# Gated cross-attention and feed-forward layer with quantised activations and ternary weights

A Trainium2 kernel in raw Bass, and a series of changes to it. Each change is traced through the code, then its result is given.

The layer runs five stages one after another: query projection, key and value projection, attention, mixing with the output projection, and the feed-forward part. Each stage opens a block with one instruction stream per engine, and `pipelined` runs most streams as integer edge rounds around a `Fori` loop, so that the parts of a step lag one another by fixed numbers of steps. Buffers are reused by index, and within a block counting semaphores alone order the engines: a producer mostly increments by 1, or by 16 for a DMA, and a consumer mostly waits for a count computed from the tile number. In `feed_forward`, a round handles `GRP` = 4 of the 16 row tiles at three depths: the first product for group `G`, the normalisation for group `G - 1`, and the turns and second product for group `G - 2`. Intermediate queries, key parts and values pass through internal DRAM tensors, and each stage waits for its stores before it ends.

## The inputs

The reference program's inputs, by name, type and shape:

~~~text
x: float32 [4, 512, 512]
ctx_2048: float32 [4, 1024, 512]
g_xattn: float32 [1]
g_ffn: float32 [1]
L0_xattn_Wq: float32 [512, 512]
L0_xattn_bq: float32 [512]
L0_xattn_Wkv: float32 [512, 1024]
L0_xattn_bkv: float32 [1024]
L0_xattn_Wp: float32 [512, 512]
L0_xattn_bp: float32 [512]
L0_ffn_w1: float32 [2048, 512]
L0_ffn_b1: float32 [2048]
L0_ffn_ln_g: float32 [2048]
L0_ffn_ln_b: float32 [2048]
L0_ffn_w2: float32 [512, 2048]
L0_ffn_b2: float32 [512]
~~~

## The kernel

This version passes the check below. Parts that the changes do not touch are left out, as marked.

~~~python
from contextlib import ExitStack
import numpy as np
import concourse.bass as bass
from concourse import mybir
F32 = mybir.dt.float32
BF16 = mybir.dt.bfloat16
FP16 = mybir.dt.float16
ALU = mybir.AluOpType
ACT = mybir.ActivationFunctionType
AX_X = mybir.AxisListType.X
RADD = bass.bass_isa.ReduceOp.add
RMAX = bass.bass_isa.ReduceOp.max
P = 128
C = 512
CT = C // P
H = 16
D = C // H
ROWS = 4 * 512
KEYS = 4 * 1024
QT = ROWS // P
KT = KEYS // P
INNER = 2048
IT = INNER // P
EPS = 1e-5
QK_SCALE = float(np.float32(1.0) / np.float32(np.sqrt(D)))
ROUND = 1.5 * 2.0 ** 23
UP16 = 1024.0
UP16S = 1536.0
UNITS = H * QT
CHUNK = 1024
NCH = KEYS // CHUNK
STEPS = UNITS * NCH
BLK = CHUNK // P
def ds(start, size):
    return bass.ds(start, size)
def after(eng, sem, value):
    if not isinstance(value, int) or value > 0:
        eng.wait_ge(sem, value)
def pipelined(eng, total, unroll, lag, step):
    edge = -(-lag // unroll)
    for r in range(edge):
        for s in range(unroll):
            step(r * unroll + s, s)
    with eng.Fori(edge * unroll, total - unroll + 1, unroll) as g:
        for s in range(unroll):
            step(g + s, s)
# ... lines 47 to 49 left out
def live(g, total):
    return not isinstance(g, int) or 0 <= g < total
def unit_of(g):
    return g >> 2 if isinstance(g, int) else (g >> 2) & (UNITS - 1)
def heads(ap):
    return ap.rearrange("p (h d) -> p h d", d=D)
def per_head(ap):
    return ap.unsqueeze(2).to_broadcast([P, H, D])
class Core:
    def __init__(self, nc, stack, stage):
        self.nc, self.stack, self.stage = nc, stack, stage
    def sb(self, name, shape, dt):
        return self.stack.enter_context(self.nc.sbuf_tensor(f"{self.stage}_{name}", shape, dt))
    def ps(self, name, shape, dt):
        return self.stack.enter_context(self.nc.psum_tensor(f"{self.stage}_{name}", shape, dt))
    def sem(self, name):
        return self.stack.enter_context(self.nc.semaphore(f"{self.stage}_{name}"))
def keep_alloc(c):
    return {
        "ident32": c.sb("ident32", [P, P], F32),
        "identb": c.sb("identb", [P, P], BF16),
# ... lines 71 to 79 left out
def project_queries(nc, t, kept, next_loads):
    with ExitStack() as stack:
# ... lines 82 to 89 left out
        q_int = [c.sb(f"q_int{i}", [P, C], BF16) for i in range(2)]
        q_stage = c.sb("q_stage", [P, H // 4, ROWS], BF16)
        small = c.sb("small", [P, 3, H], F32)
        stats = c.sb("stats", [P, 6], F32)
        mv = c.sb("mv", [P, 2, 2], F32)
        sd = c.sb("sd", [P, 2], F32)
        rstd = c.sb("rstd", [P, 2], F32)
        eps = c.sb("eps", [P, 1], F32)
        w_in = [[c.sb(f"w{w}_in{i}", [P, C], F32) for i in range(2)] for w in (1, 2)]
        w_abs = [c.sb(f"w_abs{i}", [P, C], BF16) for i in range(2)]
        sums = c.sb("sums", [P, 2, QT], F32)
        total = c.sb("total", [P, 2], F32)
        total_all = c.sb("total_all", [P, 2], F32)
        ps_in = [c.ps(f"ps_in{i}", [P, CT, P], F32) for i in range(2)]
        ps_q = [c.ps(f"ps_q{i}", [P, C], F32) for i in range(2)]
        ps_t = [c.ps(f"ps_t{i}", [P, CT, P], BF16) for i in range(2)]
        q_weights_in = c.sem("q_weights_in")
        x_loaded = [c.sem(f"x_loaded{i}") for i in range(2)]
        w_loaded = [c.sem(f"w_loaded{i}") for i in range(2)]
        w_summed = c.sem("w_summed")
        q_stored = c.sem("q_stored")
        last_q_stored = c.sem("last_q_stored")
        const = c.sem("const")
        ident_math = c.sem("ident_math")
        stats_ready = c.sem("stats_ready")
        rstd_ready = c.sem("rstd_ready")
        var_ready = c.sem("var_ready")
        sd_ready = c.sem("sd_ready")
        xn_ready = c.sem("xn_ready")
        x_turned = c.sem("x_turned")
        x_kept = c.sem("x_kept")
        q_ready = c.sem("q_ready")
        q_math = c.sem("q_math")
        qint_ready = c.sem("qint_ready")
        q_turned = c.sem("q_turned")
        q_kept = c.sem("q_kept")
        total_ready = c.sem("total_ready")
        total_all_ready = c.sem("total_all_ready")
        w_math = c.sem("w_math")
        x_tiles = t["x"].rearrange("b (i p) c -> p (b i) c", p=P)
        w_pieces = [t["L0_ffn_w1"].rearrange("(i p) c -> p i c", p=P),
                    t["L0_ffn_w2"].rearrange("o (j c) -> (o j) c", c=C).rearrange("(i p) c -> p i c", p=P)]
        QPER = 6
        def store_queries(eng, i, stored):
            eng.wait_ge(q_kept, (i + 1) * QT // 4)
            part = slice(i * ROWS // 4, (i + 1) * ROWS // 4)
            for g in range(H // 4):
                eng.dma_start(t["q_ints"][4 * g:4 * g + 4, :, part].rearrange("h d r -> (h d) r"),
                              q_stage[:, g, part]).then_inc(stored, 16)
        with nc.Block() as block:
            @block.sync
            def _(sp):
                for i in range(2):
                    sp.dma_start(x_in[i][:, :], x_tiles[:, i, :]).then_inc(x_loaded[i], 16)
                sp.dma_start(wq[:, :, :], t["L0_xattn_Wq"].rearrange("(k p) n -> p k n", p=P)).then_inc(q_weights_in, 16)
                sp.dma_start(bq[:, :], t["L0_xattn_bq"].partition_broadcast(P)).then_inc(q_weights_in, 16)
                for i in range(2):
                    for w in range(2):
                        sp.dma_start(w_in[w][i][:, :], w_pieces[w][:, i, :]).then_inc(w_loaded[i], 16)
                with sp.Fori(2, QT - 1, 2) as g:
                    for s in range(2):
                        sp.wait_ge(xn_ready, g + (s - 1))
                        sp.dma_start(x_in[s][:, :], x_tiles[:, ds(g + s, 1), :]).then_inc(x_loaded[s], 16)
                        sp.wait_ge(w_summed, 2 * (g + (s - 1)))
                        for w in range(2):
                            sp.dma_start(w_in[w][s][:, :], w_pieces[w][:, ds(g + s, 1), :]).then_inc(w_loaded[s], 16)
                for buffer, source, sem in next_loads:
                    sp.dma_start(buffer, source).then_inc(sem, 16)
                store_queries(sp, 3, last_q_stored)
                sp.wait_ge(q_stored, 16 * 3 * (H // 4))
                sp.wait_ge(last_q_stored, 16 * (H // 4))
            @block.tensor
            def _(pe):
                pe.wait_ge(const, 1)
                pe.wait_ge(q_weights_in, 32)
                def step(g, s):
                    if live(g - 1, QT):
                        r = (s - 1) % 2
                        after(pe, xn_ready, g)
                        after(pe, x_kept, g - 2)
                        for k in range(CT):
                            last = pe.transpose(ps_in[r][:, k, :], norm[r][:, k * P:(k + 1) * P], kept["ident32"][:, :])
                        last.then_inc(x_turned, 1)
                    if live(g - 2, QT):
                        after(pe, x_kept, g - 1)
                        after(pe, q_math, QPER * (g - 4) + 1)
                        for k in range(CT):
                            last = pe.matmul(ps_q[s][:, :], inT[s][:, k, :], wq[:, k, :], start=(k == 0), stop=(k == CT - 1))
                        last.then_inc(q_ready, 1)
                    if live(g - 4, QT):
                        after(pe, qint_ready, g - 3)
                        after(pe, q_kept, g - 5)
                        for k in range(CT):
                            last = pe.transpose(ps_t[s][:, k, :], q_int[s][:, k * P:(k + 1) * P], kept["identb"][:, :])
                        last.then_inc(q_turned, 1)
                pipelined(pe, QT, 2, 6, step)
            @block.scalar
            def _(act):
                act.wait_ge(const, 2)
                def step(g, s):
# ... lines 190 to 204 left out
                                           accum_out=sums[:, w, ds(g, 1)]).then_inc(w_summed, 1)
                    if live(g - 5, QT):
                        r = (s - 5) % 2
                        after(act, q_turned, g - 4)
                        act.copy(q_stage[:, :, ds((g - 5) * P, P)], ps_t[r][:, 0:CT, :]).then_inc(q_kept, 1)
                pipelined(act, QT, 2, 6, step)
            @block.gpsimd
            def _(pool):
                pool.memset(kept["ident32"][:, :], 0.0).then_inc(ident_math, 1)
                pool.wait_ge(ident_math, 1)
                pool.affine_select(out=kept["ident32"][:, :], in_=kept["ident32"][:, :], compare_op=ALU.not_equal,
                                   fill=1.0, base=0, pattern=[[-1, P]], channel_multiplier=1).then_inc(ident_math, 1)
                pool.wait_ge(ident_math, 2)
                pool.tensor_copy(kept["identb"][:, :], kept["ident32"][:, :])
                pool.tensor_copy(kept["ident16"][:, :], kept["ident32"][:, :]).then_inc(const, 1)
                for i in range(3):
                    store_queries(pool, i, q_stored)
                pool.wait_ge(total_ready, 1)
                pool.partition_all_reduce(total_all[:, :], total[:, :], P, RADD).then_inc(total_all_ready, 1)
            @block.vector
            def _(dve):
                dve.wait_ge(const, 1)
                dve.memset(eps[:, :], EPS).then_inc(const, 1)
                sq_tiles = kept["sq"][:, :].rearrange("p (h i) -> p h i", i=QT)
                def step(g, s):
                    if live(g, QT):
                        dve.wait_ge(x_loaded[s], 8 * (g - s) + 16)
                        after(dve, var_ready, g)
                        after(dve, xn_ready, g - 1)
                        dve.bn_stats(stats[:, :], x_in[s][:, :]).then_inc(stats_ready, 1)
                    if live(g - 1, QT):
                        after(dve, sd_ready, g)
# ... lines 237 to 239 left out
                    if live(g, QT):
                        if isinstance(g, int) and g == 0:
                            dve.wait_ge(stats_ready, 1)
                        dve.bn_aggr(mv[:, s, :], stats[:, :]).then_inc(var_ready, 1)
# ... lines 244 to 280 left out
def tiles_and_pieces(t):
    return (t["ctx_2048"].rearrange("b (i p) c -> p (b i) c", p=P),
            t["L0_ffn_w1"].rearrange("(i p) c -> p i c", p=P),
            t["L0_ffn_w2"].rearrange("(i p) (j c) -> p i j c", p=P, c=C))
def project_keys_values(nc, t, kept, wkv, bkv, weights_in, ctx_in, ctx_loaded, w_in, w_loaded):
    with ExitStack() as stack:
# ... lines 287 to 299 left out
        GRP = 8
# ... lines 301 to 331 left out
        UNROLL = 8
        NPER = 9
        with nc.Block() as block:
            @block.sync
            def _(sp):
                def step(g, s):
                    if live(g, KT) and live(g - 2, KT):
                        after(sp, ctx_turned, g - 1)
                        sp.dma_start(ctx_in[s % 2][:, :], ctx_tiles[:, ds(g, 1), :]).then_inc(ctx_loaded[s % 2], 16)
                        piece = w2_pieces[:, ds((g - s) >> 3, 1), s // 2, :] if s % 2 else w1_pieces[:, ds(g >> 1, 1), :]
                        after(sp, tern_ready, g - 1)
                        sp.dma_start(w_in[s % 2][:, :], piece).then_inc(w_loaded[s % 2], 16)
                    if s % 2 and live(g - 4, KT):
                        after(sp, parts_kept, 2 * (g - 3))
                        sp.dma_start(t["k_parts"][:, :, ds((g - 5) * P, 2 * P)].rearrange("h p r -> p h r"),
                                     k_stage[(s - 4) % 4 // 2][:, :, :]).then_inc(k_stored[(s - 4) % 4 // 2], 16)
                pipelined(sp, KT, UNROLL, 5, step)
                for i in range(KT // GRP):
                    sp.wait_ge(v_int_ready, (i + 1) * GRP)
                    sp.dma_start(t["v_ints"][:, :, i * GRP * D:(i + 1) * GRP * D].rearrange("h p k -> p h k"),
                                 v_int[i % 2][:, :, :, :].rearrange("p h k d -> p h (k d)")).then_inc(v_stored[i % 2], 16)
                for i in range(2):
                    sp.wait_ge(k_stored[i], 16 * KT // 4)
                    sp.wait_ge(v_stored[i], 16 * KT // GRP // 2)
            @block.tensor
            def _(pe):
                pe.wait_ge(weights_in, 32)
                def step(g, s):
# ... lines 360 to 371 left out
                    if live(g - 1, KT):
                        r = (s - 1) % 2
                        after(pe, ctx_kept, g)
                        after(pe, kv_math, NPER * (g - 2) + 1 if live(g - 2, KT) else 0)
                        for k in range(CT):
                            last = pe.matmul(ps_k[:, :], inT[r][:, k, :], wkv[:, k, 0:C], start=(k == 0), stop=(k == CT - 1))
                        last.then_inc(k_ready, 1)
                        after(pe, kv_math, NPER * (g - 2) + 4 if live(g - 2, KT) else 0)
                        for k in range(CT):
                            last = pe.matmul(ps_v[:, :], inT[r][:, k, :], wkv[:, k, C:2 * C], start=(k == 0), stop=(k == CT - 1))
# ... lines 382 to 424 left out
            def _(pool):
                def step(g, s):
                    if live(g - 2, KT):
                        r = (s - 2) % 2
                        after(pool, hi_ready, g - 1)
                        after(pool, parts_ready, g - 3)
                        pool.tensor_tensor(heads(rest[r][:, :]), heads(kq[r][:, :]), parts[r][:, :, 0, :],
                                           ALU.subtract).then_inc(rest_ready, 1)
                        after(pool, mid_ready, g - 1)
                        pool.tensor_tensor(parts[r][:, :, 2, :], heads(rest[r][:, :]), parts[r][:, :, 1, :],
                                           ALU.subtract).then_inc(parts_ready, 1)
                pipelined(pool, KT, UNROLL, 4, step)
                pool.wait_ge(v_mag, 1)
                pool.partition_all_reduce(v_top[:, :], v_max[:, :], P, RMAX).then_inc(v_max_all, 1)
                pool.wait_ge(v_math, 3)
                for i in range(KT // GRP // 2, KT // GRP):
                    block_ = v_raw[:, i * GRP:(i + 1) * GRP, :]
                    pool.tensor_tensor(block_, block_, v_inv[:, :].unsqueeze(1).to_broadcast([P, GRP, C]), ALU.mult).then_inc(v_norm, 1)
# ... lines 443 to 503 left out
def attend(nc, t, kept, o_sum, den):
    with ExitStack() as stack:
# ... lines 506 to 539 left out
        PER_HEAD = QT * NCH
        X_LAG, T_LAG, E_LAG, V_LAG, O_LAG = 1, 7, 8, 9, 13
        UNROLL = 16
        BY_ACT = (1, 3, 5, 7, 9, 11, 14)
        def kept_inc(r):
            mine = [i for i in range(UNROLL) if (i in BY_ACT) == (r in BY_ACT)]
            return 1 if r != mine[-1] else UNROLL - len(mine) + 1
        def wait_kept(eng, g, r):
            done = sum(kept_inc(i) for i in range(r + 1) if (i in BY_ACT) == (r in BY_ACT))
            after(eng, kept_act if r in BY_ACT else kept_dve, g + (done - r))
        with nc.Block() as block:
            @block.sync
            def _(sp):
                def load(h, s):
                    after(sp, scores_ready, PER_HEAD * (h - 1) + 1 if not isinstance(h, int) or h else 0)
                    sp.dma_start(k_head[:, s * KEYS:(s + 1) * KEYS],
                                 t["k_parts"][ds(h, 1), :, :].rearrange("a p r -> p (a r)")).then_inc(head_loaded, 16)
                    for part in range(3):
                        sp.dma_start(q_head[part * D:(part + 1) * D, s * ROWS:(s + 1) * ROWS],
                                     t["q_ints"][ds(h, 1), :, :].rearrange("a p r -> p (a r)")).then_inc(head_loaded, 16)
                def load_values(h, u):
                    after(sp, pv_ready, NCH * (h * QT - 1 + u))
                    sp.dma_start(v_unit[u][:, :], t["v_ints"][ds(h, 1), :, :].rearrange("a p k -> p (a k)")).then_inc(v_loaded[u], 16)
                load(0, 0)
                load_values(0, 0)
                sp.dma_start(v_unit[1][:, :], t["v_ints"][0, :, :]).then_inc(v_loaded[1], 16)
                load(1, 1)
                with sp.Fori(1, H - 2, 2) as h:
                    for s in range(2):
                        load(h + (s + 1), s)
                        for u in range(2):
                            load_values(h + s, u)
                for u in range(2):
                    load_values(H - 1, u)
# ... lines 574 to 640 left out
            def _(act):
                def step(g, s):
                    r = (s - E_LAG) % UNROLL
                    if r in BY_ACT and live(g - E_LAG, STEPS):
                        after(act, turned_ready, g - E_LAG + 1)
                        act.activation(probsT[r % 4][:, :, :], turned[r % 2][:, :, :], ACT.Copy,
                                       bias=-UP16).then_inc(kept_act, kept_inc(r))
                    if live(g - X_LAG, STEPS):
                        r = (s - X_LAG) % 8
                        u = r // NCH
                        after(act, scaled_ready, g - X_LAG + 1)
                        after(act, upped_ready, g - X_LAG - 7)
                        act.activation(expo[u][:, (r % NCH) * CHUNK:(r % NCH + 1) * CHUNK], scaled[r % 4][:, :], ACT.Exp,
                                       bias=bias[:, r:r + 1], scale=-1.0, accum_out=sums[:, r:r + 1]).then_inc(exp_ready, 1)
                        if r % NCH == NCH - 1:
                            act.wait_ge(row_ready, ((g - X_LAG) >> 2) + 1)
                            act.activation(fac[:, u * NCH:(u + 1) * NCH], bias[:, u * NCH:(u + 1) * NCH], ACT.Exp,
                                           bias=bias_row[:, u:u + 1], scale=-1.0).then_inc(fac_ready, 1)
                pipelined(act, STEPS, UNROLL, O_LAG, step)
            @block.gpsimd
            def _(pool):
                pool.wait_ge(const, 1)
                def step(unit, u):
                    if not live(unit, UNITS):
                        return
                    part = slice(u * NCH, (u + 1) * NCH)
                    pool.wait_ge(fac_ready, unit + 1)
                    after(pool, upped_ready, NCH * (unit - 1))
                    pool.tensor_tensor(fac255[:, part], fac[:, part], c255[:, :], ALU.mult).then_inc(fac255_ready, 1)
                    pool.wait_ge(fac255_ready, unit + 1)
                    after(pool, turned_ready, NCH * (unit - 1))
                    pool.tensor_tensor(den_parts[:, ds(unit * NCH, NCH)], sums[:, part], fac[:, part], ALU.mult).then_inc(den_ready, 1)
                    for j in range(NCH):
                        pool.tensor_scalar(upped[u][:, j * CHUNK:(j + 1) * CHUNK], expo[u][:, j * CHUNK:(j + 1) * CHUNK],
                                           fac255[:, u * NCH + j:u * NCH + j + 1], UP16, ALU.mult, ALU.add).then_inc(upped_ready, 1)
                pipelined(pool, UNITS, 2, 2, step)
def mix(nc, t, kept, o_sum, den, ints_T, step_1, next_loads):
    with ExitStack() as stack:
        c = Core(nc, stack, "mix")
        GRP = 4
# ... lines 681 to 728 left out
        RPER = 9
        N_LAG = GRP + 2
        x_tiles = t["x"].rearrange("b (i p) c -> p (b i) c", p=P)
        with nc.Block() as block:
            @block.sync
            def _(sp):
                sp.dma_start(wp[:, :, :], t["L0_xattn_Wp"].rearrange("(k p) n -> p k n", p=P)).then_inc(loaded, 16)
                sp.dma_start(bp[:, :], t["L0_xattn_bp"].partition_broadcast(P)).then_inc(loaded, 16)
                sp.dma_start(gate[:, :], t["g_xattn"].partition_broadcast(P)).then_inc(loaded, 16)
                for i in range(GRP):
                    sp.dma_start(x_in[i][:, :], x_tiles[:, i, :]).then_inc(x_loaded[i], 16)
                for buffer, source, sem in next_loads:
                    sp.dma_start(buffer, source).then_inc(sem, 16)
                with sp.Fori(GRP, QT - GRP + 1, GRP) as g:
                    for s in range(GRP):
                        sp.wait_ge(x_ready, g + (s - GRP + 1))
                        sp.dma_start(x_in[s][:, :], x_tiles[:, ds(g + s, 1), :]).then_inc(x_loaded[s], 16)
                for i in range(GRP):
                    sp.wait_ge(x_loaded[i], 16 * QT // GRP)
            @block.gpsimd
            def _(pool):
                pool.wait_ge(p_step_ready, 2)
                steps = p_step[:, 1, :].rearrange("p (h i) -> p h i", i=QT)
                def step(g, s):
                    if live(g, QT):
                        after(pool, out_ready, g - 1)
                        pool.tensor_tensor(heads(scaled[s % 2][:, :]), heads(o_sum[:, ds(g * C, C)]),
                                           steps[:, :, ds(g, 1)].to_broadcast([P, H, D]), ALU.mult).then_inc(scaled_ready, 1)
                        pool.wait_ge(scaled_ready, g + 1)
                        after(pool, out_turned, g - 1)
                        pool.tensor_tensor(out[s % 2][:, :], scaled[s % 2][:, :], kept["sv"][:, :], ALU.mult).then_inc(out_ready, 1)
                pipelined(pool, QT, GRP, GRP, step)
            @block.tensor
            def _(pe):
                pe.wait_ge(loaded, 48)
                def step(g, s):
                    if live(g, QT):
                        after(pe, out_kept, g - 1)
                        pe.wait_ge(out_ready, g + 1)
                        for k in range(CT):
                            last = pe.transpose(ps_in[s % 2][:, k, :], out[s % 2][:, k * P:(k + 1) * P], kept["ident32"][:, :])
                        last.then_inc(out_turned, 1)
                    if live(g - 1, QT):
                        r = (s - 1) % 2
                        after(pe, biased_ready, g - 2)
                        after(pe, out_kept, g)
                        for k in range(CT):
                            last = pe.matmul(ps_p[r][:, :], outT[r][:, k, :], wp[:, k, :], start=(k == 0), stop=(k == CT - 1))
                        last.then_inc(proj_ready, 1)
                    if live(g - N_LAG, QT):
                        after(pe, ints_kept, g - N_LAG - 1)
                        after(pe, upped_ready, g - N_LAG + 1)
                        for k in range(CT):
                            last = pe.transpose(ps_n[s % 2][:, k, :], upped[(s - N_LAG) % GRP][:, k * P:(k + 1) * P], kept["ident16"][:, :])
                        last.then_inc(ints_turned, 1)
                pipelined(pe, QT, GRP, N_LAG, step)
            @block.scalar
            def _(act):
# ... lines 787 to 789 left out
                def step(g, s):
# ... lines 791 to 798 left out
                    if live(g - 1, QT):
# ... lines 800 to 802 left out
                        act.activation(squares[i % 2][:, :], centred[i][:, :], ACT.Square, accum_out=dev[:, i:i + 1]).then_inc(dev_ready, 1)
                    if s == 0 and live(g - 1, QT):
                        act.wait_ge(dev_ready, g)
                        act.activation(sd[:, 0, :], dev[:, :], ACT.Sqrt, bias=eps[:, 0:1], scale=1.0 / C).then_inc(sd_ready, 1)
# ... lines 807 to 810 left out
            def _(dve):
# ... lines 812 to 816 left out
                def step(g, s):
                    if live(g, QT):
# ... lines 819 to 833 left out
                        dve.tensor_reduce(row[:, 0, s:s + 1], centred[s][:, :], AX_X, ALU.max,
                                          apply_absolute_value=True).then_inc(max_ready, 1)
                    if s == GRP - 1 and live(g, QT):
                        group = g >> 2
                        done = group * RPER
# ... lines 839 to 866 left out
def feed_forward(nc, t, kept, x1, ints_T, step_1, rows, loaded):
    with ExitStack() as stack:
        c = Core(nc, stack, "ffn")
        GRP = 4
        NG = QT // GRP
        NB = INNER // C
        b1, ln_g, ln_b, b2, gate = rows
        gate_tanh = c.sb("gate_tanh", [P, 1], F32)
        eps = c.sb("eps", [P, 1], F32)
        pre = [c.sb(f"pre{i}", [P, INNER], F32) for i in range(GRP)]
        act_out = [c.sb(f"act_out{i}", [P, INNER], F32) for i in range(GRP)]
        squares = c.sb("squares", [P, INNER], BF16)
        upped = [c.sb(f"upped{i}", [P, INNER], FP16) for i in range(2)]
# ... lines 880 to 894 left out
        ps_t = [c.ps(f"ps_t{i}", [P, IT // 2, P], FP16) for i in range(2)]
        ps_o = [c.ps(f"ps_o{i}", [P, C], F32) for i in range(2)]
        const = c.sem("const")
        gate_ready = c.sem("gate_ready")
        h_ready = c.sem("h_ready")
        pre_ready = c.sem("pre_ready")
        silu_ready = c.sem("silu_ready")
        gelu_ready = c.sem("gelu_ready")
        mean_ready = c.sem("mean_ready")
        dev_ready = c.sem("dev_ready")
        sd_ready = c.sem("sd_ready")
        rstd_ready = c.sem("rstd_ready")
        shift_ready = c.sem("shift_ready")
        norm_ready = c.sem("norm_ready")
        gain_ready = c.sem("gain_ready")
        y_ready = c.sem("y_ready")
        y_sq_ready = c.sem("y_sq_ready")
        y_max_ready = c.sem("y_max_ready")
        rms_ready = c.sem("rms_ready")
        row_math = c.sem("row_math")
        upped_ready = c.sem("upped_ready")
        ints_turned = c.sem("ints_turned")
        ints_kept = c.sem("ints_kept")
        out_ready = c.sem("out_ready")
        biased_ready = c.sem("biased_ready")
        result_ready = c.sem("result_ready")
        stored = [c.sem(f"stored{i}") for i in range(2)]
        RPER = 7
        out_tiles = t["out"].rearrange("b (i p) c -> p (b i) c", p=P)
        with nc.Block() as block:
            @block.sync
            def _(sp):
                with sp.Fori(0, QT - 1, 2) as g:
                    for s in range(2):
                        sp.wait_ge(result_ready, g + (s + 1))
                        sp.dma_start(out_tiles[:, ds(g + s, 1), :], x1[:, ds((g + s) * C, C)]).then_inc(stored[s], 16)
                for s in range(2):
                    sp.wait_ge(stored[s], 16 * QT // 2)
            @block.tensor
            def _(pe):
                def round_(G, _):
                    def first_product(i):
                        if live(G, NG):
                            tile = G * GRP + i
                            ints = pe.snap(tile * P) if not isinstance(tile, int) else tile * P
                            for j in range(NB):
                                after(pe, pre_ready, (tile - 1) * NB + (j + 1))
                                for k in range(CT):
                                    last = pe.matmul(ps_h[j][:, :], ints_T[:, k, ds(ints, P)], kept["w1T"][:, k, j * C:(j + 1) * C],
                                                     start=(k == 0), stop=(k == CT - 1))
                                last.then_inc(h_ready, 1)
                    def turn(i):
                        if live(G - 2, NG):
                            tile = (G - 2) * GRP + i
                            pe.wait_ge(upped_ready, tile + 1)
                            for half in range(2):
                                after(pe, ints_kept, 2 * tile - 1 + half)
                                for k in range(IT // 2):
                                    at = (half * (IT // 2) + k) * P
                                    last = pe.transpose(ps_t[half][:, k, :], upped[i % 2][:, at:at + P], kept["ident16"][:, :])
                                last.then_inc(ints_turned, 1)
                    def second_product(i):
                        if live(G - 2, NG):
                            tile = (G - 2) * GRP + i
                            pe.wait_ge(ints_kept, 2 * (tile + 1))
                            after(pe, biased_ready, tile - 1)
                            for k in range(IT):
                                last = pe.matmul(ps_o[i % 2][:, :], intsT2[i][:, k, :], kept["w2T"][:, k, :],
                                                 start=(k == 0), stop=(k == IT - 1))
                            last.then_inc(out_ready, 1)
                    if isinstance(G, int) and G > NG:
                        turn(0)
                        turn(1)
                        turn(2)
                        second_product(0)
                        turn(3)
                        for i in range(1, GRP):
                            second_product(i)
                        return
                    first_product(0)
                    turn(0)
                    turn(1)
                    first_product(1)
                    turn(2)
                    turn(3)
                    first_product(2)
                    first_product(3)
                    for i in range(GRP):
                        second_product(i)
                pipelined(pe, NG, 1, 3, round_)
            @block.scalar
            def _(act):
                act.wait_ge(loaded, 80)
                act.activation(gate_tanh[:, :], gate[:, :], ACT.Tanh).then_inc(gate_ready, 1)
                act.wait_ge(const, 2)
                def round_(G, _):
                    if live(G - 1, NG):
                        act.wait_ge(dev_ready, G * GRP)
                        act.activation(sd[:, :], dev[:, :], ACT.Sqrt, bias=eps[:, 0:1], scale=1.0 / INNER).then_inc(sd_ready, 1)
                    if live(G - 2, NG):
                        act.wait_ge(y_sq_ready, (G - 1) * GRP)
                        act.activation(rms[:, :], y_sq[:, :], ACT.Sqrt, bias=eps[:, 0:1], scale=1.0 / INNER).then_inc(rms_ready, 1)
                    if live(G - 1, NG):
                        for i in range(GRP):
                            act.wait_ge(shift_ready, G)
                            after(act, upped_ready, (G - 2) * GRP + (i + 1))
                            act.activation(act_out[i][:, :], pre[i][:, :], ACT.Identity, bias=shift[:, i:i + 1],
                                           scale=rstd[:, i:i + 1]).then_inc(norm_ready, 1)
                    if live(G, NG):
                        first = G * GRP
                        for i in range(GRP):
                            act.wait_ge(pre_ready, (first + i + 1) * NB)
                            act.activation(pre[i][:, :], pre[i][:, :], ACT.Silu).then_inc(silu_ready, 1)
                        for i in range(GRP):
                            act.wait_ge(silu_ready, first + i + 1)
                            act.activation(pre[i][:, :], pre[i][:, :], ACT.Gelu, accum_out=h_sum[:, i:i + 1]).then_inc(gelu_ready, 1)
                        for i in range(GRP):
                            after(act, dev_ready, first + i)
                            act.wait_ge(mean_ready, first + i + 1)
                            act.activation(squares[:, :], pre[i][:, :], ACT.Square, bias=mean_neg[:, i:i + 1],
                                           accum_out=dev[:, i:i + 1]).then_inc(dev_ready, 1)
                        act.wait_ge(dev_ready, first + GRP)
                    if live(G - 1, NG):
                        first = (G - 1) * GRP
                        for i in range(GRP):
                            after(act, y_sq_ready, first + i)
                            act.wait_ge(y_ready, first + i + 1)
                            act.activation(squares[:, :], act_out[i][:, :], ACT.Square, accum_out=y_sq[:, i:i + 1]).then_inc(y_sq_ready, 1)
                pipelined(act, NG, 1, 3, round_)
            @block.gpsimd
            def _(pool):
                pool.memset(inv_n[:, :], -1.0 / INNER).then_inc(const, 1)
                pool.wait_ge(const, 2)
                pool.wait_ge(loaded, 80)
                def round_(G, _):
                    if live(G - 1, NG):
                        pool.wait_ge(mean_ready, G * GRP)
                        pool.wait_ge(rstd_ready, G)
                        pool.tensor_tensor(shift[:, :], mean_neg[:, :], rstd[:, :], ALU.mult).then_inc(shift_ready, 1)
                        for i in range(GRP):
                            pool.wait_ge(norm_ready, (G - 1) * GRP + (i + 1))
                            pool.tensor_tensor(act_out[i][:, :], act_out[i][:, :], ln_g[:, :], ALU.mult).then_inc(gain_ready, 1)
                    if live(G, NG):
                        for i in range(GRP):
                            pool.wait_ge(gelu_ready, G * GRP + (i + 1))
                            pool.tensor_tensor(mean_neg[:, i:i + 1], h_sum[:, i:i + 1], inv_n[:, i:i + 1], ALU.mult).then_inc(mean_ready, 1)
                pipelined(pool, NG, 1, 3, round_)
            @block.vector
            def _(dve):
                dve.memset(eps[:, :], EPS).then_inc(const, 1)
                dve.wait_ge(loaded, 80)
                dve.wait_ge(gate_ready, 1)
                def round_(G, _):
                    if live(G - 1, NG):
                        dve.wait_ge(sd_ready, G)
                        dve.reciprocal(rstd[:, :], sd[:, :]).then_inc(rstd_ready, 1)
                    if live(G - 2, NG):
                        first = (G - 2) * GRP
                        done = (G - 2) * RPER
# ... lines 1054 to 1066 left out
                    def quantise(i):
                        if live(G - 2, NG):
                            tile = (G - 2) * GRP + i
                            after(dve, ints_turned, 2 * (tile - 1))
                            dve.tensor_scalar(upped[i % 2][:, :], act_out[i][:, :], row[:, 4, i:i + 1], UP16S,
                                              ALU.mult, ALU.add).then_inc(upped_ready, 1)
                    def keep(i):
                        if live(G - 2, NG):
                            tile = (G - 2) * GRP + i
                            after(dve, out_ready, tile - GRP + 1)
                            for half in range(2):
                                dve.wait_ge(ints_turned, 2 * tile + 1 + half)
                                dve.tensor_scalar(intsT2[i][:, half * (IT // 2):(half + 1) * (IT // 2), :], ps_t[half][:, :, :],
                                                  -UP16S, None, ALU.add).then_inc(ints_kept, 1)
                    def first_product(i):
                        if live(G, NG):
                            tile = G * GRP + i
                            at = dve.snap(tile) if not isinstance(tile, int) else tile
                            after(dve, norm_ready, tile - GRP + 1)
                            for j in range(NB):
                                dve.wait_ge(h_ready, tile * NB + (j + 1))
                                dve.scalar_tensor_tensor(pre[i][:, j * C:(j + 1) * C], ps_h[j][:, :], step_1[:, ds(at, 1)],
                                                         b1[:, j * C:(j + 1) * C], ALU.mult, ALU.add).then_inc(pre_ready, 1)
                    def offset(i):
                        if live(G - 1, NG):
                            tile = (G - 1) * GRP + i
                            dve.wait_ge(gain_ready, tile + 1)
                            dve.tensor_tensor(act_out[i][:, :], act_out[i][:, :], ln_b[:, :], ALU.add).then_inc(y_ready, 1)
                            dve.wait_ge(y_ready, tile + 1)
                            dve.tensor_reduce(y_max[:, i:i + 1], act_out[i][:, :], AX_X, ALU.max,
                                              apply_absolute_value=True).then_inc(y_max_ready, 1)
                    def second_product(i):
                        if live(G - 2, NG):
                            tile = (G - 2) * GRP + i
                            after(dve, result_ready, tile)
                            dve.wait_ge(out_ready, tile + 1)
                            dve.scalar_tensor_tensor(biased[:, :], ps_o[i % 2][:, :], step_2[:, i:i + 1], b2[:, :],
                                                     ALU.mult, ALU.add).then_inc(biased_ready, 1)
                            dve.wait_ge(biased_ready, tile + 1)
                            dve.scalar_tensor_tensor(x1[:, ds(tile * C, C)], biased[:, :], gate_tanh[:, 0:1], x1[:, ds(tile * C, C)],
                                                     ALU.mult, ALU.add).then_inc(result_ready, 1)
                    quantise(0)
# ... lines 1109 to 1119 left out
                    for i in range(GRP):
                        offset(i)
                        second_product(i)
                pipelined(dve, NG, 1, 3, round_)
def gated_layer(nc, x, ctx_2048, g_xattn, g_ffn, L0_xattn_Wq, L0_xattn_bq, L0_xattn_Wkv, L0_xattn_bkv, L0_xattn_Wp, L0_xattn_bp,
                L0_ffn_w1, L0_ffn_b1, L0_ffn_ln_g, L0_ffn_ln_b, L0_ffn_w2, L0_ffn_b2, out):
    t = {
# ... lines 1127 to 1131 left out
        "k_parts": nc.dram_tensor("k_parts", (H, 3 * D, KEYS), BF16, kind="Internal").ap(),
        "q_ints": nc.dram_tensor("q_ints", (H, D, ROWS), BF16, kind="Internal").ap(),
        "v_ints": nc.dram_tensor("v_ints", (H, P, KT * D), BF16, kind="Internal").ap(),
    }
    with ExitStack() as stack:
        c = Core(nc, stack, "layer")
        kept = keep_alloc(c)
        with ExitStack() as kv_stack:
# ... lines 1140 to 1153 left out
            project_keys_values(nc, t, kept, wkv, bkv, kv_loaded, ctx_in, ctx_loaded, w_in, w_loaded)
        o_sum = c.sb("o_sum", [P, ROWS // P * C], F32)
        den = c.sb("den", [P, UNITS], F32)
        attend(nc, t, kept, o_sum, den)
        ints_T = c.sb("ints_T", [P, CT, ROWS], BF16)
        step_1 = c.sb("step_1", [P, QT], F32)
        sources = (L0_ffn_b1, L0_ffn_ln_g, L0_ffn_ln_b, L0_ffn_b2, g_ffn)
        rows = [c.sb(name, [P, source.shape[0]], F32) for name, source in zip(("b1", "ln_g", "ln_b", "b2", "gate"), sources)]
        rows_loaded = c.sem("rows_loaded")
        mix(nc, t, kept, o_sum, den, ints_T, step_1,
            [(row[:, :], source.partition_broadcast(P), rows_loaded) for row, source in zip(rows, sources)])
        feed_forward(nc, t, kept, o_sum, ints_T, step_1, rows, rows_loaded)
_INS = ["x", "ctx_2048", "g_xattn", "g_ffn", "L0_xattn_Wq", "L0_xattn_bq", "L0_xattn_Wkv", "L0_xattn_bkv", "L0_xattn_Wp", "L0_xattn_bp",
        "L0_ffn_w1", "L0_ffn_b1", "L0_ffn_ln_g", "L0_ffn_ln_b", "L0_ffn_w2", "L0_ffn_b2"]
_OUTS = [((4, 512, C), "float32")]
def kernel(**inputs):
# ... lines 1170 to 1175 left out
    for name in _INS:
        a = _np.ascontiguousarray(inputs[name])
        arrays[f"in_{name}_dram"] = a
        args.append(nc.dram_tensor(f"in_{name}_dram", a.shape, _mybir.dt.from_np(a.dtype), kind="ExternalInput").ap())
    for i, (shape, dtype) in enumerate(_OUTS):
        dt = _mybir.dt.from_np(_np.dtype(dtype))
        args.append(nc.dram_tensor(f"out_{i}_dram", shape, dt, kind="ExternalOutput").ap())
    gated_layer(nc, *args)
    r = _run(nc, [arrays], core_ids=[0])
    return r.results[0]["out_0_dram"]
~~~

## The check

Each version is built for the chip and then run in the instruction-level simulator with its race detector on. The run must end, and the outputs must be finite and agree with the reference within bounds. A version can fail by a data race (a PSUM bank conflict among them), a semaphore race, a deadlock, NaN or inf, wrong values, a read of memory that it has not written, or a refusal by the build. The simulator fills memory that was never written with NaN and refuses most reads of bytes that still belong to an earlier tile.

## Change 1, to the kernel above

~~~diff
--- before.py
+++ after.py
@@ -907,6 +907,7 @@
         shift_ready = c.sem("shift_ready")
         norm_ready = c.sem("norm_ready")
         gain_ready = c.sem("gain_ready")
+        gain_last = c.sem("gain_last")
         y_ready = c.sem("y_ready")
         y_sq_ready = c.sem("y_sq_ready")
         y_max_ready = c.sem("y_max_ready")
@@ -921,6 +922,8 @@
         stored = [c.sem(f"stored{i}") for i in range(2)]
         RPER = 7
         out_tiles = t["out"].rearrange("b (i p) c -> p (b i) c", p=P)
+        def by_vector(G, i):
+            return isinstance(G, int) and G == NG and i == 0
         with nc.Block() as block:
             @block.sync
             def _(sp):
@@ -1032,6 +1035,8 @@
                         pool.wait_ge(rstd_ready, G)
                         pool.tensor_tensor(shift[:, :], mean_neg[:, :], rstd[:, :], ALU.mult).then_inc(shift_ready, 1)
                         for i in range(GRP):
+                            if by_vector(G, i):
+                                continue
                             pool.wait_ge(norm_ready, (G - 1) * GRP + (i + 1))
                             pool.tensor_tensor(act_out[i][:, :], act_out[i][:, :], ln_g[:, :], ALU.mult).then_inc(gain_ready, 1)
                     if live(G, NG):
@@ -1090,7 +1095,12 @@
                     def offset(i):
                         if live(G - 1, NG):
                             tile = (G - 1) * GRP + i
-                            dve.wait_ge(gain_ready, tile + 1)
+                            if by_vector(G, i):
+                                dve.wait_ge(norm_ready, tile + 1)
+                                dve.tensor_tensor(act_out[i][:, :], act_out[i][:, :], ln_g[:, :], ALU.mult).then_inc(gain_last, 1)
+                                dve.wait_ge(gain_last, 1)
+                            else:
+                                dve.wait_ge(gain_ready, tile + 1 - sum(by_vector(G, j) for j in range(i)))
                             dve.tensor_tensor(act_out[i][:, :], act_out[i][:, :], ln_b[:, :], ALU.add).then_inc(y_ready, 1)
                             dve.wait_ge(y_ready, tile + 1)
                             dve.tensor_reduce(y_max[:, i:i + 1], act_out[i][:, :], AX_X, ALU.max,
~~~

The change moves the `ln_g` multiply of `act_out[0]` in round `G == NG` from gpsimd to vector, where it signals the new semaphore `gain_last`, and lowers later `gain_ready` waits of that round by one. Two things are to be checked: whether each `gain_ready` wait in `offset` equals gpsimd's count once its tile is multiplied, and whether vector's multiply is ordered after scalar's write and before the `ln_b` add.

Gpsimd makes four `gain_ready` increments in each of the rounds `G` = 1, 2 and 3, so the count is 12 when round 4 begins. There `by_vector(G, 0)` skips tile 12, and the multiplies of `act_out[1]`, `act_out[2]` and `act_out[3]` raise the count to 13, 14 and 15. For these tiles `offset` waits for 14 - 1, 15 - 1 and 16 - 1. In earlier rounds the subtracted sum is 0 and the wait is `tile + 1`. Each wait equals the count at that tile's own multiply.

For tile 12 vector waits for `norm_ready` 13. Scalar raises this semaphore once per tile, so 13 is its write of `act_out[0]`. Vector's multiply then raises `gain_last` to 1, and `dve.wait_ge(gain_last, 1)` stands before the `ln_b` add. The page "VectorE: DVE Perf Modes" of the Trainium skill says that the drain between two consecutive operations does not make a same-engine read after write safe, and that a semaphore does.

The old wait for `gain_ready` 13 already depended on `norm_ready` 13 through gpsimd, so vector waits for nothing that it did not need earlier.

Verdict: it passes the check.

Result: the version passed the check.

## Change 2, on top of change 1

~~~diff
--- before.py
+++ after.py
@@ -923,7 +923,7 @@
         RPER = 7
         out_tiles = t["out"].rearrange("b (i p) c -> p (b i) c", p=P)
         def by_vector(G, i):
-            return isinstance(G, int) and G == NG and i == 0
+            return isinstance(G, int) and G == NG and i % 2 == 1
         with nc.Block() as block:
             @block.sync
             def _(sp):
@@ -1098,7 +1098,7 @@
                             if by_vector(G, i):
                                 dve.wait_ge(norm_ready, tile + 1)
                                 dve.tensor_tensor(act_out[i][:, :], act_out[i][:, :], ln_g[:, :], ALU.mult).then_inc(gain_last, 1)
-                                dve.wait_ge(gain_last, 1)
+                                dve.wait_ge(gain_last, (i + 1) // 2)
                             else:
                                 dve.wait_ge(gain_ready, tile + 1 - sum(by_vector(G, j) for j in range(i)))
                             dve.tensor_tensor(act_out[i][:, :], act_out[i][:, :], ln_b[:, :], ALU.add).then_inc(y_ready, 1)
~~~

The change makes `by_vector` select odd `i` instead of `i == 0` in round `G == NG`, and makes vector wait for `gain_last` at `(i + 1) // 2`. Two things are to be checked: whether each `gain_last` wait covers the multiply issued just before it, and whether the `gain_ready` waits for even `i` match the increments gpsimd still makes.

In round 4 `by_vector` is true for `i` = 1 and `i` = 3, so vector issues two multiplies that increment `gain_last`. The first, for tile 13, brings it to 1, and its wait is `(1 + 1) // 2` = 1. The second, for tile 15, brings it to 2, and its wait is `(3 + 1) // 2` = 2. The second wait cannot pass on the first increment, so each `ln_b` add follows the multiply of its own tile. Before the multiplies vector waits for `norm_ready` 14 and 16, which are scalar's writes of `act_out[1]` and `act_out[3]`.

Gpsimd enters round 4 with `gain_ready` at 12, four from each of rounds 1 to 3. It skips both odd tiles and multiplies `act_out[0]`, reaching 13, and `act_out[2]`, reaching 14.

In `offset`, `i` = 0 subtracts an empty sum from 13 and waits for 13. For `i` = 2 one earlier index is vector's, so the wait is 15 - 1 = 14. Both counts are reached by the multiply of the same tile, and every tile is multiplied once.

Verdict: it passes the check.

Result: the version passed the check.

## Change 3, to the kernel above

~~~diff
--- before.py
+++ after.py
@@ -962,15 +962,6 @@
                                 last = pe.matmul(ps_o[i % 2][:, :], intsT2[i][:, k, :], kept["w2T"][:, k, :],
                                                  start=(k == 0), stop=(k == IT - 1))
                             last.then_inc(out_ready, 1)
-                    if isinstance(G, int) and G > NG:
-                        turn(0)
-                        turn(1)
-                        turn(2)
-                        second_product(0)
-                        turn(3)
-                        for i in range(1, GRP):
-                            second_product(i)
-                        return
                     first_product(0)
                     turn(0)
                     turn(1)
~~~

The change removes the tensor engine's separate order for rounds above `NG` in `feed_forward`, so these rounds run the common sequence of `first_product`, `turn` and `second_product`. Two things are to be checked: whether `first_product` issues nothing in those rounds, and whether `turn(3)` before `second_product(0)` leaves no circular wait among `upped_ready`, `ints_kept` and `out_ready`.

`first_product` does its work under `if live(G, NG)`. For an integer `G` above 4 that is false, so its four calls issue neither a wait nor a product. What remains of the common order in round 5 is `turn(0)` to `turn(3)` and then `second_product(0)` to `second_product(3)`. The removed branch had `second_product(0)` before `turn(3)`, so that pair is all that changes places. In round 6 `live(4, NG)` is false and nothing is issued.

`turn(3)` handles tile 15. It waits for `upped_ready` 16, raised by `quantise(3)`, which waits for `ints_turned` 28, the count after `turn(1)`. It also waits for `ints_kept` 29 and 30, raised by `keep(2)`, which needs `ints_turned` 29 and 30 from `turn(2)` and `out_ready` 11 from round 4.

The moved product raises `out_ready` to 13. On vector, the `keep` calls of round 5 need at most 12, and `second_product(0)`, which needs 13, is called in the loop that ends the round, behind every `quantise` and `keep`. `turn(3)` therefore waits for nothing behind itself, and the chain stays open.

Verdict: it passes the check.

Result: the version passed the check.

## Change 4, on top of change 3

~~~diff
--- before.py
+++ after.py
@@ -907,6 +907,7 @@
         shift_ready = c.sem("shift_ready")
         norm_ready = c.sem("norm_ready")
         gain_ready = c.sem("gain_ready")
+        gain_last = c.sem("gain_last")
         y_ready = c.sem("y_ready")
         y_sq_ready = c.sem("y_sq_ready")
         y_max_ready = c.sem("y_max_ready")
@@ -921,6 +922,8 @@
         stored = [c.sem(f"stored{i}") for i in range(2)]
         RPER = 7
         out_tiles = t["out"].rearrange("b (i p) c -> p (b i) c", p=P)
+        def by_vector(G, i):
+            return isinstance(G, int) and G == NG and i % 2 == 1
         with nc.Block() as block:
             @block.sync
             def _(sp):
@@ -1023,6 +1026,8 @@
                         pool.wait_ge(rstd_ready, G)
                         pool.tensor_tensor(shift[:, :], mean_neg[:, :], rstd[:, :], ALU.mult).then_inc(shift_ready, 1)
                         for i in range(GRP):
+                            if by_vector(G, i):
+                                continue
                             pool.wait_ge(norm_ready, (G - 1) * GRP + (i + 1))
                             pool.tensor_tensor(act_out[i][:, :], act_out[i][:, :], ln_g[:, :], ALU.mult).then_inc(gain_ready, 1)
                     if live(G, NG):
~~~

The change adds `gain_last` and `by_vector`, and makes gpsimd skip the `ln_g` multiply for odd `i` in round `G == NG`. Two things are to be checked: whether `act_out[1]` and `act_out[3]` of that round receive `ln_g` before `offset` adds `ln_b`, and whether the increments left on `gain_ready` meet every wait in `offset`.

In round 4 gpsimd's loop continues past `i` = 1 and `i` = 3, and `ln_g` appears in no multiply in `offset`. `gain_last` is created but nothing increments it or waits for it. Tiles 13 and 15 therefore have no `ln_g` multiply on any engine. `offset(1)` waits for `gain_ready` 14, which the multiply of `act_out[2]` supplies, and then adds `ln_b` to an unscaled `act_out[1]`. This is a fault of values, and it would show only in a comparison of outputs at the end of a run.

The end is not reached. `gain_ready` is 12 after rounds 1 to 3, and round 4 adds two, for `act_out[0]` and `act_out[2]`, so it stops at 14. The waits in `offset` are `tile + 1`: 13, 14, 15 and 16. The first two pass, and `offset(2)` waits for 15 with no increment left.

Vector is in order, so it never issues `second_product(2)` for tile 10, and sync waits for `result_ready` 11 with 10 made. Vector also never reaches round 5's `quantise(0)`, so tensor's `turn(0)` waits for `upped_ready` 13. All of them depend on the stopped vector queue.

Verdict: it deadlocks.

Result: the version deadlocked.

~~~text
DeadlockException: Deadlock detected!
simulate(): machine quiescent with 9 timeline(s) still parked — deadlock:
  The program has branches, so an instruction said to be still to come may never run.
  Core 0: DVE is stuck at I-7089 (TensorTensor, kernel.py:1090): ffn_gain_ready (Sem211) is 14 and must be >= 15. Everything found on this core that adds to it has run; PL I-6705 (TensorTensor, kernel.py:1032) is the last in program order.
  Core 0: PL is stuck at I-7181 (EventSemaphore, just after kernel.py:1032): barrier_Pool_Activation_PE_DVE_SP_gather (Sem96) is 0 and must be >= 4. SP I-7178 (Drain) would add 1, but comes 9 instructions after I-7354, where SP is stuck; 3 more instructions would add to it.
[cut]
~~~
